# A change to a kernel

A Trainium2 kernel in raw Bass for eight cores. Each change is traced through the code before it is run; then its result is given, and at the end why.

## The inputs

From the reference program:

~~~python
kernel_name = 'mk_seq_postln_d1_jaxref_1024_ab2f21'
~~~

The reference program's inputs, by name, type and shape, before any split over the cores:

~~~text
L0_attn_x: float32 [4, 4096, 1024]
L0_attn_wq: float32 [1024, 1024]
L0_attn_wk: float32 [1024, 1024]
L0_attn_wv: float32 [1024, 1024]
L0_attn_wgq: float32 [1024, 512]
L0_attn_wgk: float32 [1024, 512]
L0_attn_wgv: float32 [1024, 512]
L0_attn_r_out_w: float32 [512, 1024]
L0_attn_gate_local_w: float32 [16, 64]
L0_attn_gate_remote_w: float32 [16, 64]
L0_attn_w_out: float32 [1024, 1024]
L0_ffn_router_w: float32 [8, 1024]
L0_ffn_router_b: float32 [8]
L0_ffn_lang_w: float32 [4, 1024]
L0_ffn_lang_b: float32 [4]
L0_ffn_w1: float32 [8, 1024, 4096]
L0_ffn_b1: float32 [8, 4096]
L0_ffn_w2: float32 [8, 4096, 1024]
L0_ffn_b2: float32 [8, 1024]
~~~

## The kernel

This version passes the check below. Parts that the changes do not touch are left out, as marked.

~~~python
from contextlib import ExitStack
import numpy as np
import ml_dtypes
import concourse.bass as bass
import concourse.mybir as mybir
from concourse.bass_utils import run_bass_kernel_spmd
F32 = mybir.dt.float32
BF16 = mybir.dt.bfloat16
I32 = mybir.dt.int32
AF = mybir.ActivationFunctionType
ALU = mybir.AluOpType
AX = mybir.AxisListType.X
BF16NP = ml_dtypes.bfloat16
D = 1024
# ... lines 15 to 17 left out
NE = 8
BT = 128
SG = 5
NSUB = BT // 128
NSLOT = NE * SG
NBLK = 2048 // BT
CAP = SG * BT
NUNIT = SG * NSUB
TB = 6 if (NUNIT - 1) % 2 == 0 else 4
FAR = 200000.0
XR = 8
PVG = ((0, 6), (6, 11), (11, 16))
NP0 = 60
# ... lines 31 to 37 left out
C_MB = C_VBH + NSLOT
C_TRI = C_MB + NE * NBLK
# ... lines 40 to 46 stand in the diff
    def din(name, shape, dt=F32):
        return nc.dram_tensor(name, shape, dt, kind="ExternalInput").ap()
# ... lines 49 to 52 left out
    identb_in = din("identb", [128, 128], BF16)
    poolw_in = din("poolw", [128, 126], BF16)
# ... lines 55 to 58 left out
    wq_in = din("wq", [128, 8192])
    wk_in = din("wk", [128, 8192])
    wv_in = din("wv", [128, 8192])
    wo_in = din("wo", [128, 8192])
    wgq_in = din("wgq", [128, 4096])
# ... lines 64 to 68 left out
    w1_in = din("w1", [NE, 4, 128, 8192])
    w2_in = din("w2", [NE, 4, 128, 8192])
    cst_in = din("cst", [128, NCST])
    tri_in = din("tri", [128, 256], BF16)
    tokid_in = din("tokid", [128, NT * 16], I32)
    out_ap = nc.dram_tensor("out", [2048, D], F32, kind="ExternalOutput").ap()
# ... lines 75 to 82 stand in the diff
            return es.enter_context(nc.sbuf_tensor(name, shape, dt))
        def sem(name):
            return es.enter_context(nc.semaphore(name))
        id_b = sb("id_b", [128, 128], BF16)
        cst = sb("cst_s", [128, NCST], F32)
# ... lines 88 to 97 left out
        W0 = sba("W0", [128, 8192], BF16)
        W1 = sba("W1", [128, 8192], BF16)
# ... lines 100 to 112 left out
        x1bb = sba("x1bb", [128, D], BF16)
# ... lines 114 to 117 left out
        poolw = sba("poolw_s", [128, 126], BF16)
# ... lines 119 to 124 left out
        ln_s = sba("ln_s", [128, 8], F32)
# ... lines 126 to 153 left out
        x1_tc = [x1_t0, x1_t1]
# ... lines 155 to 162 left out
        def sbf(name, shape, dt):
            return es_ffn.enter_context(nc.sbuf_tensor(name, shape, dt))
        w1A = sbf("w1A", [128, 4 * 8192], BF16)
# ... lines 166 to 176 left out
        hom = sbf("hom", [128, NSLOT], F32)
        esf = sbf("esf", [128, NSLOT], F32)
        bsf = sbf("bsf", [128, NSLOT], F32)
        usf = sbf("usf", [128, NSLOT], F32)
        t40 = sbf("t40", [128, NSLOT], F32)
        vb = sbf("vb", [128, NSLOT], F32)
        ess = sbf("ess", [128, NSLOT], F32)
# ... lines 184 to 190 stand in the diff
        fin320 = sbf("fin320", [128, 8 * NSLOT], F32)
        fin320b = sbf("fin320b", [128, 8 * NSLOT], F32)
        st2 = sbf("st2", [128, 32], F32)
        w2B = sbf("w2B", [128, 4 * 8192], BF16)
        hT = [sbf(f"hT{i}", [128, 32 * BT], BF16) for i in range(SG)]
        xg = [sbf(f"xg{i}", [128, D], BF16) for i in range(NUNIT)]
        xTs = [sbf(f"xTs{i}", [128, 8 * BT], BF16) for i in range(2)]
        b1s = [sbf(f"b1s{i}", [128, 32], F32) for i in range(SG)]
        b2s = sbf("b2s", [128, D], F32)
# ... lines 200 to 205 stand in the diff
        d_wq = sem("d_wq")
        d_wv = sem("d_wv")
        d_wgq = sem("d_wgq")
        d_wgk = sem("d_wgk")
        d_wgv = sem("d_wgv")
        d_wg = sem("d_wg")
        d_ro = sem("d_ro")
# ... lines 213 to 218 stand in the diff
        d_cast = sem("d_cast")
        d_wA = [sem(f"d_wA{i}") for i in range(4)]
# ... lines 221 to 227 stand in the diff
        d_y = [sem(f"d_y{i}") for i in range(2)]
        d_xr = [sem(f"d_xr{i}") for i in range(4)]
# ... lines 230 to 236 left out
        t_p = sem("t_p")
        t_gate = sem("t_gate")
        t_gq = sem("t_gq")
# ... lines 240 to 251 left out
        t_h = sem("t_h")
        t_s2 = sem("t_s2")
# ... lines 254 to 256 left out
        s_ex = sem("s_ex")
        s_sq = sem("s_sq")
# ... lines 259 to 264 stand in the diff
        s_gelu = sem("s_gelu")
        s_sq2 = sem("s_sq2")
# ... lines 267 to 269 left out
        v_own = sem("v_own")
# ... lines 271 to 297 left out
        v_y = sem("v_y")
        v_t = sem("v_t")
# ... lines 300 to 310 stand in the diff
                if 2 <= k < 10:
                    t.wait_ge(v_xt, k - 1)
                elif k >= 14:
                    t.wait_ge(v_xt, k - 3)
                for dc in range(8):
                    ins = t.transpose(bank[:, :].bitcast(BF16)[:, dc * 128:(dc + 1) * 128],
                                      xb[n % XR][:, dc * 128:(dc + 1) * 128], id_b[:, :])
# ... lines 318 to 329 left out
            def keys(G, first, mc, lo, n):
# ... lines 331 to 334 left out
                ins.then_inc(t_p, 1)
            def queries(G, first, dc, lo):
# ... lines 337 to 340 left out
                ins.then_inc(t_p, 1)
            def vals(G, first, pos, nh):
# ... lines 343 to 347 left out
                ins.then_inc(t_p, 1)
# ... lines 349 to 355 left out
            def lat_queries(m, p, lo):
# ... lines 357 to 359 left out
                ins.then_inc(t_gq, 1)
# ... lines 361 to 508 left out
            t.wait_ge(d_wk, 16)
# ... lines 510 to 517 left out
            t.wait_ge(d_wq, 16)
# ... lines 519 to 523 left out
            t.wait_ge(d_wv, 16)
# ... lines 525 to 530 left out
            t.wait_ge(v_p, NP0)
# ... lines 532 to 547 left out
            for kc in range(8):
                ins = t.matmul(PB[7][:, :], xpT2[:, kc * 128:(kc + 1) * 128],
# ... lines 550 to 555 stand in the diff
            t.wait_ge(d_ro, 16)
            latent(0)
            local(0)
            t.wait_ge(s_ex, 128)
            t.wait_ge(v_pvg, 24)
# ... lines 561 to 567 stand in the diff
                elif k == 1:
                    heads_transposed(7)
                elif k == 2:
                    router(6)
                elif k == 4:
                    out_proj(7)
                elif k == 11:
                    x1_transposed(7)
                elif k == 13:
                    router(7)
            for n in range(2):
                for mc in range(8):
# ... lines 580 to 598 stand in the diff
            local(1)
# ... lines 600 to 609 left out
            def transposed_tokens(s):
                for u in range(NSUB):
# ... lines 612 to 617 left out
                    for kc in range(8):
                        ins = t.transpose(bank[:, kc * 128:(kc + 1) * 128],
                                          xg[k][:, kc * 128:(kc + 1) * 128], id_b[:, :])
                    ins.then_inc(t_xT, 1)
            transposed_tokens(0)
            for g in range(NE):
                for j in range(SG):
                    s = g * SG + j
                    t.wait_ge(v_xT, NSUB * (s + 1))
# ... lines 627 to 633 stand in the diff
                            for fq in range(4):
                                f8 = 4 * (q % 2) + fq
                                for kc in range(8):
                                    ins = t.matmul(PB[q % 4][:, fq * 128:(fq + 1) * 128],
                                                   w1A[:, c * 8192 + (f8 * 8 + kc) * 128:
# ... lines 639 to 641 left out
                            ins.then_inc(t_h, 1)
                        if c == 1 and j + 1 < SG:
                            transposed_tokens(s + 1)
                for j in range(SG):
                    s = g * SG + j
                    t.wait_ge(s_gelu, 8 * (s + 1))
                    for u in range(NSUB):
# ... lines 649 to 652 left out
                        elif g >= 1:
                            t.wait_ge(v_y, 2 * i)
                        bank = 4 + 2 * (k % 2)
                        for c in range(4):
# ... lines 657 to 663 stand in the diff
                                    ins = t.matmul(PB[bank + nh][:, :],
                                                   hT[j][:, f * BT + u * 128: f * BT + u * 128 + 128],
                                                   w2B[:, c * 8192 + f8 * 1024 + nh * 512:
                                                       c * 8192 + f8 * 1024 + nh * 512 + 512],
                                                   start=(f == 0), stop=(f == 31))
                            ins.then_inc(t_s2, 1)
# ... lines 670 to 672 left out
        def vector_program(v):
# ... lines 674 to 679 left out
            v.memset(lp[:, :], 0.0).then_inc(v_init, 1)
# ... lines 681 to 687 stand in the diff
                pos = k % 10
                v.tensor_copy(xT[:, :].rearrange("p (k c) -> p k c", k=8)[:, :, pos * 128:(pos + 1) * 128],
                              bank[:, :].bitcast(BF16).rearrange("p (k c) -> p k c", k=8)).then_inc(v_xt, 1)
            def key_copy(G, mc, lo, n):
                v.wait_ge(t_p, G + 1)
                v.tensor_copy(KT[:, mc * 1280 + lo:mc * 1280 + lo + n], PB[G % 4][:, 0:n]).then_inc(v_p, 1)
            def query_copy(G, dc, n):
                v.wait_ge(t_p, G + 1)
                v.tensor_copy(QT[:, dc * 1024 + n * 512:dc * 1024 + (n + 1) * 512],
                              PB[G % 4][:, :]).then_inc(v_p, 1)
            def value_copy(G, pos, nh):
                v.wait_ge(t_p, G + 1)
# ... lines 700 to 702 left out
            def gate_values(own, b):
                v.wait_ge(s_gate, b + 1)
                v.tensor_scalar(gexp[:, :], gexp[:, :], 1.0, None, ALU.add).then_inc(v_own, 1)
# ... lines 706 to 842 left out
            def choices(own, b):
# ... lines 844 to 865 left out
                for k in range(3):
                    v.wait_ge(v_own, own)
                    v.tensor_tensor(cumx[:, 8 * k + 8:8 * k + 16], cumx[:, 8 * k:8 * k + 8],
                                    ohb[:, 8 * k:8 * k + 8], ALU.add).then_inc(v_own, 1)
                    own += 1
                v.wait_ge(v_own, own)
                v.tensor_tensor(cumb[:, :], cumx[:, 24:32], ohb[:, 24:32], ALU.add).then_inc(v_oh, 1)
# ... lines 873 to 878 left out
            def places(own, b):
                v.wait_ge(t_pos, b + 1)
                v.tensor_tensor(e8(posx), PB[7][:, 64:96].rearrange("p (t c) -> p t c", c=8),
                                cst[:, C_E2048:C_E2048 + 8].unsqueeze(1).to_broadcast((128, 4, 8)),
                                ALU.add).then_inc(v_pos, 1)
# ... lines 884 to 890 left out
                v.reduce_sum(vv3[:, :, 1], e8(rl), axis=AX).then_inc(v_own, 1)
# ... lines 892 to 933 left out
            for pos in range(10):
# ... lines 935 to 940 stand in the diff
            v.wait_ge(t_xp, 1)
# ... lines 942 to 945 left out
            for bank, dst, done, out in ((PB[6], GKbd, t_gk, v_gk), (PB[7], GVbd, t_gv, v_gv)):
# ... lines 947 to 996 left out
            v.tensor_tensor(mb[:, :].rearrange('p (e m) -> p e m', e=NE),
                            PB[7][:, 96:104].unsqueeze(2).to_broadcast((128, NE, NBLK)),
                            cst[:, C_MB:C_MB + NE * NBLK].rearrange('p (e m) -> p e m', e=NE), ALU.is_gt).then_inc(v_own, 1)
            own += 1
            v.wait_ge(v_own, own)
            v.reduce_sum(nb[:, :], mb[:, :].rearrange('p (e m) -> p e m', e=NE), axis=AX).then_inc(v_own, 1)
# ... lines 1003 to 1005 left out
            v.tensor_scalar(ov[:, :], nb[:, :], -float(SG), 0.0, ALU.add, ALU.max).then_inc(v_own, 1)
            own += 1
            v.wait_ge(v_own, own)
            v.tensor_scalar(fgr[:, :], hcap[:, :], -1.0, float(SG), ALU.mult, ALU.add).then_inc(v_own, 1)
            own += 1
            v.wait_ge(v_own, own)
            v.tensor_tensor(trim[:, :].rearrange('p (e m) -> p e m', e=NE),
                            ov[:, :].unsqueeze(1).to_broadcast((128, NE, NE)),
                            cst[:, C_TRI:C_TRI + NE * NE].rearrange('p (e m) -> p e m', e=NE), ALU.mult).then_inc(v_own, 1)
            own += 1
            v.wait_ge(v_own, own)
            v.reduce_sum(ovi[:, :], trim[:, :].rearrange('p (e m) -> p e m', e=NE), axis=AX).then_inc(v_own, 1)
            own += 1
            v.wait_ge(v_own, own)
            v.tensor_tensor(trim[:, :].rearrange('p (e m) -> p e m', e=NE),
                            fgr[:, :].unsqueeze(1).to_broadcast((128, NE, NE)),
                            cst[:, C_TRI:C_TRI + NE * NE].rearrange('p (e m) -> p e m', e=NE), ALU.mult).then_inc(v_own, 1)
            own += 1
            v.wait_ge(v_own, own)
            v.reduce_sum(fga[:, :], trim[:, :].rearrange('p (e m) -> p e m', e=NE), axis=AX).then_inc(v_own, 1)
# ... lines 1026 to 1028 left out
            v.tensor_scalar(fga[:, :], fga[:, :], -float(SG), None, ALU.add).then_inc(v_own, 1)
# ... lines 1030 to 1037 left out
            v.tensor_tensor(hom[:, :].rearrange('p (g j) -> p g j', g=NE),
                            nb[:, :].unsqueeze(2).to_broadcast((128, NE, SG)),
                            cst[:, C_J:C_J + NSLOT].rearrange('p (g j) -> p g j', g=NE), ALU.is_gt).then_inc(v_own, 1)
# ... lines 1041 to 1050 left out
            v.reduce_sum(esf[:, :], fin320[:, :].rearrange('p (s e) -> p s e', e=NE), axis=AX).then_inc(v_own, 1)
# ... lines 1052 to 1054 left out
            v.scalar_tensor_tensor(usf[:, :], esf[:, :], float(NE) - 0.5, fre[:, :], ALU.is_lt, ALU.mult).then_inc(v_own, 1)
            own += 1
            v.wait_ge(v_own, own)
            v.tensor_tensor(t40[:, :], esf[:, :], cst[:, C_G:C_G + NSLOT], ALU.subtract).then_inc(v_own, 1)
            own += 1
            v.wait_ge(v_own, own)
            v.tensor_tensor(t40[:, :], t40[:, :], usf[:, :], ALU.mult).then_inc(v_own, 1)
            own += 1
            v.wait_ge(v_own, own)
            v.tensor_tensor(ess[:, :], t40[:, :], cst[:, C_G:C_G + NSLOT], ALU.add).then_inc(v_own, 1)
            own += 1
            v.wait_ge(v_own, own)
            v.scalar_tensor_tensor(vb[:, :], esf[:, :], float(NBLK), fr[:, :], ALU.mult, ALU.add).then_inc(v_own, 1)
            own += 1
            v.wait_ge(v_own, own)
            v.scalar_tensor_tensor(vb[:, :], vb[:, :], SG - FAR, bsf[:, :], ALU.add, ALU.subtract).then_inc(v_own, 1)
            own += 1
            v.wait_ge(v_own, own)
            v.tensor_tensor(vb[:, :], vb[:, :], usf[:, :], ALU.mult).then_inc(v_own, 1)
            own += 1
            v.wait_ge(v_own, own)
            v.tensor_tensor(hom[:, :], hom[:, :], cst[:, C_VBH:C_VBH + NSLOT], ALU.mult).then_inc(v_own, 1)
            own += 1
            v.wait_ge(v_own, own)
            v.scalar_tensor_tensor(vb[:, :], vb[:, :], FAR, hom[:, :], ALU.add, ALU.add).then_inc(v_own, 1)
            own += 1
            v.wait_ge(v_own, own)
            v.tensor_scalar(vb[:, :], vb[:, :], float(BT), None, ALU.mult).then_inc(v_own, 1)
            own += 1
            v.wait_ge(v_own, own)
            for u in range(NSUB):
# ... lines 1086 to 1102 stand in the diff
                    i = s * NSUB + u
                    v.wait_ge(t_xT, i + 1)
                    if s >= 2:
                        v.wait_ge(t_h, 8 * (s - 1))
# ... lines 1107 to 1110 left out
            def answer_rows(own, lo):
# ... lines 1112 to 1121 left out
                v.reduce_sum(ev8, fin320[:, 0:56].rearrange("p (a b) -> p a b", a=8), axis=AX).then_inc(v_own, 1)
# ... lines 1123 to 1136 left out
                v.reduce_sum(ce8, fin320b[:, 0:64].rearrange("p (a b) -> p a b", a=8), axis=AX).then_inc(v_own, 1)
                own += 1
                v.wait_ge(v_own, own)
                v.scalar_tensor_tensor(ro8_, ce8, float(BT), r8, ALU.mult, ALU.add).then_inc(v_own, 1)
                own += 1
                v.wait_ge(v_own, own)
                v.tensor_scalar(ro8_, ro8_, -float(CAP), None, ALU.add).then_inc(v_own, 1)
# ... lines 1144 to 1159 left out
                v.tensor_tensor(d320, d320, cst[:, C_SB:C_SB + NSLOT].unsqueeze(1).to_broadcast((128, 8, NSLOT)),
                                ALU.add).then_inc(v_own, 1)
# ... lines 1162 to 1167 left out
                v.scalar_tensor_tensor(v8, ev8, float(CAP), r8, ALU.mult, ALU.add).then_inc(v_own, 1)
# ... lines 1169 to 1181 left out
            for g in range(NE):
                for j in range(SG):
                    s = g * SG + j
                    v.wait_ge(d_b1[j], 16 * (g + 1))
                    for q in range(8):
                        v.wait_ge(t_h, 8 * s + q + 1)
                        v.tensor_tensor(PB[q % 4][:, :].rearrange("p (f c) -> p f c", c=BT),
                                        PB[q % 4][:, :].rearrange("p (f c) -> p f c", c=BT),
                                        b1s[j][:, 4 * q:4 * q + 4].unsqueeze(2).to_broadcast((128, 4, BT)),
                                        ALU.add).then_inc(v_hb, 1)
                        if q == 3 and j + 1 < SG:
                            token_copy(s + 1)
                for k in range(NUNIT):
# ... lines 1195 to 1198 left out
                    v.wait_ge(t_s2, 4 * i + 4)
# ... lines 1200 to 1202 left out
                    for nh in range(2):
                        v.tensor_tensor(yst[i % 2][:, nh * 512:(nh + 1) * 512], PB[4 + 2 * (k % 2) + nh][:, :],
                                        b2s[:, nh * 512:(nh + 1) * 512], ALU.add).then_inc(v_y, 1)
                    if g == 0 and k < 4:
                        own = answer_rows(own, 8 * k)
            for i in range(NT):
# ... lines 1209 to 1214 left out
                v.scalar_tensor_tensor(xr, g1, pw[:, 2 * i:2 * i + 1], xr, ALU.mult, ALU.add).then_inc(v_own, 1)
# ... lines 1216 to 1225 left out
        def scalar_program(s):
            s.wait_ge(v_init, 7)
            def gate_exp(b):
# ... lines 1229 to 1231 left out
                s.activation(gexp[:, :], PB[4][:, 0:256], AF.Exp, scale=-1.0).then_inc(s_gate, 1)
            def lat_query_copy(m, p):
                z = 4 * m + p
                s.wait_ge(t_gq, z + 1)
                if z >= 4:
                    s.wait_ge(t_ls, z - 3)
                s.activation(GQT[:, p * 512:(p + 1) * 512], PB[p][:, :], AF.Identity).then_inc(s_gq, 1)
            def lat_exp(m, p):
# ... lines 1240 to 1243 left out
                s.activation(eP[z % 2][:, :], PB[4 + p % 2][:, :], AF.Exp, scale=0.125).then_inc(s_le, 1)
# ... lines 1245 to 1254 left out
            def norm(tc):
                s.wait_ge(v_nm1, tc + 1)
                s.activation(combT[:, :], x1_tc[tc % 2][:, :], AF.Square, bias=ln_s[:, 1:2],
                             accum_out=ln_s[:, 2:3]).then_inc(s_sq, 1)
                s.wait_ge(s_sq, tc + 1)
                s.activation(ln_s[:, 3:4], ln_s[:, 2:3], AF.Ln, scale=1.0 / 1024, bias=eps_c[:, :]).then_inc(s_ln, 1)
                s.wait_ge(s_ln, tc + 1)
# ... lines 1262 to 1267 stand in the diff
                s.wait_ge(t_x1t, 2 * tc + 2)
                s.activation(x1Tf[:, 512:1024], PB[6][:, :], AF.Identity).then_inc(s_x1t, 1)
# ... lines 1270 to 1276 left out
            def local(b):
                for u in range(128 * b, 128 * b + 128):
# ... lines 1279 to 1282 left out
                    s.activation(Pt[u % 4][:, :], PB[u % 3][:, 0:384], AF.Exp, scale=0.125).then_inc(s_ex, 1)
# ... lines 1284 to 1309 left out
            for sl in range(NSLOT):
                j = sl % SG
                if sl >= SG:
                    s.wait_ge(t_s2, 4 * NSUB * (sl - SG + 1))
                for q in range(8):
                    s.wait_ge(v_hb, 8 * sl + q + 1)
                    s.activation(hT[j][:, q * 4 * BT:(q + 1) * 4 * BT], PB[q % 4][:, :],
                                 AF.Gelu).then_inc(s_gelu, 1)
            for i in range(NT):
# ... lines 1319 to 1324 left out
                s.activation(st2[:, o + 3:o + 4], st2[:, o + 2:o + 3], AF.Ln, scale=1.0 / 1024,
                             bias=eps_c[:, :]).then_inc(s_ln2, 1)
                s.wait_ge(s_ln2, i + 1)
                s.activation(st2[:, o + 4:o + 5], st2[:, o + 3:o + 4], AF.Exp, scale=-0.5).then_inc(s_rsd2, 1)
                s.wait_ge(v_nmr, i + 1)
                s.activation(xr, xr, AF.Identity, scale=st2[:, o + 4:o + 5],
                             bias=st2[:, o + 5:o + 6]).then_inc(s_out, 1)
        def gpsimd_program(g):
            bc_list = g.to_reg(NE * 2048 - 1)
# ... lines 1334 to 1340 stand in the diff
                if n in (8, 9):
                    g.wait_ge(t_xt, n - 7)
                elif n >= 10:
# ... lines 1344 to 1354 stand in the diff
            for n in range(4, 10):
                x_load(n)
            g.dma_start(W1[:, :], wq_in).then_inc(d_wq, 16)
# ... lines 1358 to 1361 left out
            g.dma_start(wgv_t[:, :], wgv_in).then_inc(d_wgv, 16)
            g.dma_start(ro_t[:, :], ro_in).then_inc(d_ro, 16)
# ... lines 1364 to 1388 stand in the diff
                    if n >= 1:
                        g.wait_ge(d_ids, 16 * n)
# ... lines 1391 to 1418 stand in the diff
                for k in range(NUNIT):
                    sl, u = gr * SG + k // NSUB, k % NSUB
                    if gr >= 1:
# ... lines 1422 to 1431 stand in the diff
                                         bass.IndirectOffsetOnAxis(ap=idg[k][:, 0:1], axis=0),
                                         bounds_check=bc_tok, oob_is_err=False).then_inc(d_xg[k], 16)
            def first_biases(gr):
                for j in range(SG):
                    sl = gr * SG + j
                    if gr >= 1:
                        g.wait_ge(v_hb, 8 * (sl - SG + 1))
                    g.indirect_dma_start(b1s[j][:, :], None, b1_in,
                                         bass.IndirectOffsetOnAxis(ap=b1i[:, sl:sl + 1], axis=0),
                                         bounds_check=bc_b1, oob_is_err=False).then_inc(d_b1[j], 16)
            def second_bias(sl):
                if sl >= 1:
                    g.wait_ge(v_y, 2 * NSUB * sl)
# ... lines 1445 to 1463 stand in the diff
                g.memset(idg[k][:, :], 0).then_inc(g_own, 1)
            g.wait_ge(g_own, NUNIT)
# ... lines 1466 to 1487 stand in the diff
            for i in range(NT):
                if i >= 8:
                    g.wait_ge(v_t, i - 7)
                for k in range(2):
                    g.indirect_dma_start(w2B[:, :].bitcast(F32)[:, (i % 8) * 2048 + k * 1024:(i % 8) * 2048 + k * 1024 + 1024],
                                         None, ys,
# ... lines 1494 to 1501 stand in the diff
            y.dma_start(lrb[:, :], lrb_in).then_inc(d_const, 16)
            y.dma_start(cst[:, :], cst_in).then_inc(d_const, 16)
            y.dma_start(tri[:, :], tri_in).then_inc(d_const, 16)
            y.dma_start(tokid[:, :], tokid_in).then_inc(d_const, 16)
            y.dma_start(maskT[:, :], mask_in).then_inc(d_const, 16)
            y.dma_start(latmask[:, :], latmask_in).then_inc(d_const, 16)
            y.wait_ge(v_init, 2)
# ... lines 1509 to 1543 stand in the diff
                    elif c == 3:
                        for q in range(4):
                            y.dma_start(w1A[:, :].bitcast(F32)[:, q * 4096:(q + 1) * 4096]
                                        .rearrange("p (t d) -> p t d", t=4),
                                        x1s[4 * q:4 * q + 4, :, :].rearrange("t p d -> p t d")).then_inc(d_xr[q], 16)
# ... lines 1549 to 1555 stand in the diff
                    y.dma_start(ys[(gr * SG + k // NSUB) * BT + (k % NSUB) * 128:
                                   (gr * SG + k // NSUB) * BT + (k % NSUB) * 128 + 128, :],
                                yst[i % 2][:, :]).then_inc(d_y[i % 2], 16)
            for i in range(NT):
                y.wait_ge(s_out, i + 1)
                y.dma_start(out_ap[i * 128:(i + 1) * 128, :],
                            w1A[:, :].bitcast(F32)[:, i * 1024:(i + 1) * 1024]).then_inc(d_out[i % 2], 16)
# ... lines 1563 to 1571 left out
def _build_cst():
    m = np.zeros((128, NCST), np.float32)
    e, sl = np.arange(NE), np.arange(NSLOT)
# ... lines 1575 to 1577 left out
    m[:, C_J:C_J + NSLOT] = sl % SG
    m[:, C_G:C_G + NSLOT] = sl // SG
    m[:, C_VBH:C_VBH + NSLOT] = (sl // SG) * NBLK + sl % SG - FAR
    m[:, C_MB:C_MB + NE * NBLK] = np.tile(np.arange(NBLK) * BT, NE)
    m[:, C_TRI:C_TRI + NE * NE] = np.tril(np.ones((NE, NE))).reshape(-1)
    m[:, C_SB:C_SB + NSLOT] = sl * BT
# ... lines 1584 to 1589 stand in the diff
    q = np.arange(128)[None, :]
# ... lines 1591 to 1595 left out
    return np.concatenate(m, axis=1).astype(BF16NP)
# ... lines 1597 to 1601 left out
def kernel(L0_attn_x, L0_attn_wq, L0_attn_wk, L0_attn_wv, L0_attn_wgq, L0_attn_wgk,
# ... lines 1603 to 1614 left out
    poolw = np.zeros((128, 126), np.float32)
# ... lines 1616 to 1653 left out
        own = x[b, half * 2048:(half + 1) * 2048]
# ... lines 1655 to 1670 left out
~~~

## The check

Each version is built for the chip and then run in the instruction-level simulator with its race detector on. The run must end, and the outputs must be finite and agree with the reference within bounds. A version can fail by a data race, a semaphore race, a deadlock, NaN or inf, wrong values, a read of memory that it has not written, or a refusal by the build. The simulator fills memory that was never written with NaN and refuses most reads of bytes that still belong to an earlier tile. The race detector takes semaphore waits and drains, with what follows from them, as order. Queue order serves between TensorE's matmuls and transposes, except in the row-tile case below; on another engine it does not order a compute instruction's write after an earlier compute instruction's read, whatever the distance. It also counts as data races, when nothing orders them, two engines on one PSUM bank and 32-partition quadrant, reads included; two matmuls from different row tiles of one tiling mode into one bank and quadrant; and two Pool instructions in which different Q7 cores both read or both write the same 16 partitions, the cores being counted from each operand's start partition. A wait on an engine's compute instruction covers its earlier compute instructions. Most reads of SBUF or PSUM bytes last written under another tensor's name are refused, padding included.

## Change 1, to the kernel above

~~~diff
--- before.py
+++ after.py
@@ -40,7 +40,8 @@
 C_SB = C_TRI + NE * NE
 C_P = C_SB + NSLOT
 C_M2048 = C_P + NSUB
-NCST = C_M2048 + 7
+C_P4 = C_M2048 + 7
+NCST = C_P4 + 1
 def build_program():
     nc = bass.Bass("TRN2", target_bir_lowering=False)
     es = ExitStack()
@@ -75,8 +76,12 @@
     x1s = nc.dram_tensor("x1s", [NT, 128, D], F32).ap()
     x1b = nc.dram_tensor("x1b", [2048, D], BF16).ap()
     idtab = nc.dram_tensor("idtab", [NE * 2048, 16], I32).ap()
-    w1s = nc.dram_tensor("w1s", [NE * 4 * 128, 8192], BF16).ap()
-    w2s = nc.dram_tensor("w2s", [NE * 4 * 128, 8192], BF16).ap()
+    w1s = nc.dram_tensor("w1s", [NE * 2 * 128, 8192], BF16).ap()
+    w2s = nc.dram_tensor("w2s", [NE * 2 * 128, 8192], BF16).ap()
+    wk_s = nc.dram_tensor("wk_s", [128, 8192], BF16).ap()
+    wq_s = nc.dram_tensor("wq_s", [128, 8192], BF16).ap()
+    wv_s = nc.dram_tensor("wv_s", [128, 8192], BF16).ap()
+    wgq_s = nc.dram_tensor("wgq_s", [128, 4096], BF16).ap()
     ys = nc.dram_tensor("ys", [NSLOT * BT, D], F32).ap()
     with es:
         def sb(name, shape, dt):
@@ -184,7 +189,8 @@
         xi = sbf("xi", [128, NSLOT * NSUB], I32)
         b1i = sbf("b1i", [128, NSLOT], I32)
         b2i = sbf("b2i", [128, NSLOT], I32)
-        wi = sbf("wi", [128, 4 * NSLOT], I32)
+        wi = sbf("wi", [128, 2 * NSLOT], I32)
+        wf = sbf("wf", [128, 8 * NSLOT], I32)
         yi = sbf("yi", [128, 2 * NT], I32)
         frb = sbf("frb", [128, NSLOT], F32)
         fin8 = sbf("fin8", [128, 40], F32)
@@ -200,6 +206,7 @@
         idg = [sbf(f"idg{i}", [128, 16], I32) for i in range(NUNIT)]
         yst = [sbf(f"yst{i}", [128, D], F32) for i in range(2)]
         es_ffn.close()
+        d_id = sem("d_ident")
         d_const = sem("d_const")
         d_xb = [sem(f"d_xb{i}") for i in range(XR)]
         d_wk = sem("d_wk")
@@ -213,6 +220,14 @@
         d_wo = sem("d_wo")
         d_xre = [sem("d_xre0"), sem("d_xre1")]
         d_x1 = sem("d_x1")
+        d_wks = sem("d_wks")
+        d_wqs = sem("d_wqs")
+        d_wvs = sem("d_wvs")
+        d_wgqs = sem("d_wgqs")
+        d_wk2 = sem("d_wk2")
+        d_wq2 = sem("d_wq2")
+        d_wv2 = sem("d_wv2")
+        d_wgq2 = sem("d_wgq2")
         d_x1b = sem("d_x1b")
         d_idz = sem("d_idz")
         d_ids = sem("d_ids")
@@ -221,7 +236,7 @@
         d_wB = [sem(f"d_wB{i}") for i in range(4)]
         d_fA = [sem(f"d_fA{i}") for i in range(4)]
         d_fB = [sem(f"d_fB{i}") for i in range(4)]
-        d_id = [sem(f"d_id{i}") for i in range(NUNIT)]
+        d_idg = [sem(f"d_idg{i}") for i in range(NUNIT)]
         d_xg = [sem(f"d_xg{i}") for i in range(NUNIT)]
         d_b1 = [sem(f"d_b1_{i}") for i in range(SG)]
         d_b2 = sem("d_b2")
@@ -259,6 +274,7 @@
         s_ln = sem("s_ln")
         s_rsd = sem("s_rsd")
         s_x1 = sem("s_x1")
+        s_x1b = sem("s_x1b")
         s_x1t = sem("s_x1t")
         s_e4 = sem("s_e4")
         s_e8 = sem("s_e8")
@@ -300,11 +316,10 @@
         v_nm = sem("v_nm")
         v_nmr = sem("v_nmr")
         g_own = sem("g_own")
-        g_x1b = sem("g_x1b")
         def ring(T):
             return (T + 2) % 10
         def tensor_program(t):
-            t.wait_ge(d_const, 16 * 11)
+            t.wait_ge(d_id, 32)
             def x_transposes(k, n):
                 t.wait_ge(d_xb[n % XR], 16 * (n // XR + 1))
                 bank = PB[4 + k % 2] if k < 10 else PB[(k - 10) % 4]
@@ -550,6 +565,7 @@
                                wgv_t[:, kc * 512:(kc + 1) * 512], start=(kc == 0), stop=(kc == 7))
             ins.then_inc(t_gv, 1)
             t.wait_ge(d_wgq, 16)
+            t.wait_ge(d_const, 16 * 9)
             t.wait_ge(v_gk, 1)
             t.wait_ge(v_gv, 1)
             t.wait_ge(s_gate, 1)
@@ -561,7 +577,7 @@
             for k in range(10, 18):
                 x_transposes(k, k + 24)
             t.wait_ge(v_xt, 18)
-            t.wait_ge(d_wk, 32)
+            t.wait_ge(d_wk2, 16)
             def last_tiles(k):
                 if k == 0:
                     x1_transposed(6)
@@ -580,19 +596,19 @@
                     keys(G, NP0, mc, 512 * n, 512)
                     last_tiles(G - NP0)
                     G += 1
-            t.wait_ge(d_wq, 32)
+            t.wait_ge(d_wq2, 16)
             for n in range(2):
                 for dc in range(8):
                     queries(G, NP0, dc, 512 * n)
                     G += 1
-            t.wait_ge(d_wv, 32)
+            t.wait_ge(d_wv2, 16)
             for pos in range(8):
                 for nh in range(2):
                     vals(G, NP0, pos, nh)
                     G += 1
             t.wait_ge(v_p, NP1)
             gates()
-            t.wait_ge(d_wgq, 32)
+            t.wait_ge(d_wgq2, 16)
             t.wait_ge(s_gate, 2)
             t.wait_ge(v_lg, 8)
             latent(1)
@@ -627,7 +643,7 @@
                     for c in range(4):
                         t.wait_ge(d_wA[c], 16 * (g + 1))
                         if j >= 1:
-                            t.wait_ge(d_fA[c], 16 * ((SG - 1) * g + j))
+                            t.wait_ge(d_fA[c], (64 if c < 2 else 16) * ((SG - 1) * g + j))
                         for q in (2 * c, 2 * c + 1):
                             if 8 * s + q >= 4:
                                 t.wait_ge(s_gelu, 8 * s + q - 3)
@@ -657,7 +673,7 @@
                             if u == 0:
                                 t.wait_ge(d_wB[c], 16 * (g + 1))
                                 if j >= 1:
-                                    t.wait_ge(d_fB[c], 16 * ((SG - 1) * g + j))
+                                    t.wait_ge(d_fB[c], (64 if c < 2 else 16) * ((SG - 1) * g + j))
                             for f8 in range(8):
                                 f = 8 * c + f8
                                 for nh in range(2):
@@ -681,7 +697,6 @@
             v.memset(V[:, :], 1.0).then_inc(v_init, 1)
             v.wait_ge(v_init, 7)
             v.wait_ge(d_idz, 16)
-            v.wait_ge(d_const, 16 * 11)
             def x_copy(k):
                 v.wait_ge(t_xt, k + 1)
                 bank = PB[4 + k % 2] if k < 10 else PB[(k - 10) % 4]
@@ -935,6 +950,7 @@
                 for nh in range(2):
                     value_copy(G, pos, nh)
                     G += 1
+            v.wait_ge(d_const, 16 * 9)
             v.wait_ge(t_pool, 32)
             v.tensor_copy(xpb[0:64, :], PS[0:64, 3072:4096]).then_inc(v_xp, 1)
             own = gate_values(own, 0)
@@ -1086,17 +1102,22 @@
                 v.tensor_scalar(xi[:, u * NSLOT:(u + 1) * NSLOT], vb[:, :], cst[:, C_P + u:C_P + u + 1], None, ALU.add)
             v.tensor_copy(b2i[:, :], ess[:, :])
             v.tensor_scalar(b1i[:, :], ess[:, :], 128.0, cst[:, C_P:C_P + 1], ALU.mult, ALU.add)
-            v.tensor_scalar(t40[:, :], ess[:, :], 512.0, -FAR, ALU.mult, ALU.add).then_inc(v_own, 1)
-            own += 1
-            v.wait_ge(v_own, own)
-            v.tensor_tensor(t40[:, :], t40[:, :], usf[:, :], ALU.mult).then_inc(v_own, 1)
-            own += 1
-            v.wait_ge(v_own, own)
-            v.tensor_scalar(t40[:, :], t40[:, :], cst[:, C_P:C_P + 1], FAR, ALU.add, ALU.add).then_inc(v_own, 1)
-            own += 1
-            v.wait_ge(v_own, own)
-            for c in range(4):
-                ins = v.tensor_scalar(wi[:, c * NSLOT:(c + 1) * NSLOT], t40[:, :], 128.0 * c, None, ALU.add)
+            v.tensor_scalar(t40[:, :], ess[:, :], 256.0, -FAR, ALU.mult, ALU.add)
+            v.tensor_scalar(vb[:, :], ess[:, :], 2048.0, -FAR, ALU.mult, ALU.add).then_inc(v_own, 1)
+            own += 1
+            v.wait_ge(v_own, own)
+            v.tensor_tensor(t40[:, :], t40[:, :], usf[:, :], ALU.mult)
+            v.tensor_tensor(vb[:, :], vb[:, :], usf[:, :], ALU.mult).then_inc(v_own, 1)
+            own += 1
+            v.wait_ge(v_own, own)
+            v.tensor_scalar(t40[:, :], t40[:, :], cst[:, C_P:C_P + 1], FAR, ALU.add, ALU.add)
+            v.tensor_scalar(vb[:, :], vb[:, :], cst[:, C_P4:C_P4 + 1], FAR, ALU.add, ALU.add).then_inc(v_own, 1)
+            own += 1
+            v.wait_ge(v_own, own)
+            for c in range(2):
+                v.tensor_scalar(wi[:, c * NSLOT:(c + 1) * NSLOT], t40[:, :], 128.0 * c, None, ALU.add)
+            for k in range(8):
+                ins = v.tensor_scalar(wf[:, k * NSLOT:(k + 1) * NSLOT], vb[:, :], 512.0 * (k // 4) + k % 4, None, ALU.add)
             ins.then_inc(v_tab, 1)
             def token_copy(s):
                 for u in range(NSUB):
@@ -1262,6 +1283,10 @@
                 s.activation(ln_s[:, 4:5], ln_s[:, 3:4], AF.Exp, scale=-0.5).then_inc(s_rsd, 1)
             def normed(tc):
                 s.wait_ge(v_nmr1, tc + 1)
+                if tc >= 1:
+                    s.wait_ge(d_x1b, 16 * tc)
+                s.activation(x1bb[:, :], x1_tc[tc % 2][:, :], AF.Identity, scale=ln_s[:, 4:5],
+                             bias=ln_s[:, 5:6]).then_inc(s_x1b, 1)
                 s.activation(x1_tc[tc % 2][:, :], x1_tc[tc % 2][:, :], AF.Identity, scale=ln_s[:, 4:5],
                              bias=ln_s[:, 5:6]).then_inc(s_x1, 1)
             def x1_copy(tc):
@@ -1334,7 +1359,8 @@
             bc_tok = g.to_reg(2047)
             bc_b1 = g.to_reg(NE * 128 - 1)
             bc_b2 = g.to_reg(NE - 1)
-            bc_w = g.to_reg(NE * 512 - 1)
+            bc_w = g.to_reg(NE * 256 - 1)
+            bc_wf = g.to_reg(NE * 2048 - 1)
             bc_y = g.to_reg(NSLOT * BT - 1)
             def x_load(n):
                 i = n if n < 34 else n - 24
@@ -1344,11 +1370,17 @@
                     g.wait_ge(t_pool, n - 9)
                 g.dma_start(xb[n % XR][:, :], x_comb[i, :, :]).then_inc(d_xb[n % XR], 16)
             def cast(i):
-                src, dst = (w1_in, w1s) if (i // 4) % 2 == 0 else (w2_in, w2s)
-                e, c = i // 8, i % 4
-                r = (4 * e + c) * 128
+                src, dst = (w1_in, w1s) if i % 2 == 0 else (w2_in, w2s)
+                e, c = i // 4, (i // 2) % 2
+                r = (2 * e + c) * 128
+                if i >= 2:
+                    g.wait_ge(d_cast, 16 * (i - 1))
                 g.dma_start(dst[r:r + 128, :].rearrange("p (a b) -> (p a) b", b=2048),
-                            src[e, c, :, :].rearrange("p (a b) -> (p a) b", b=2048)).then_inc(d_cast, 16)
+                            src[e, 2 + c, :, :].rearrange("p (a b) -> (p a) b", b=2048)).then_inc(d_cast, 16)
+            def own_first(gr, c):
+                g.dma_start(w1A[:, c * 8192:(c + 1) * 8192], w1_in[gr, c, :, :]).then_inc(d_wA[c], 16)
+            def own_second(gr, c):
+                g.dma_start(w2B[:, c * 8192:(c + 1) * 8192], w2_in[gr, c, :, :]).then_inc(d_wB[c], 16)
             for n in range(4):
                 x_load(n)
             g.dma_start(W0[:, :], wk_in).then_inc(d_wk, 16)
@@ -1364,25 +1396,16 @@
             for n in range(18, 30):
                 x_load(n)
             g.wait_ge(t_p, 24)
+            g.wait_ge(d_wks, 16)
             g.dma_start(W0[:, :], wv_in).then_inc(d_wv, 16)
             for n in range(30, 34):
                 x_load(n)
             g.wait_ge(t_p, 40)
+            g.wait_ge(d_wqs, 16)
             g.dma_start(W1[:, 0:4096], wgq_in).then_inc(d_wgq, 16)
             g.dma_start(wo_t[:, :], wo_in).then_inc(d_wo, 16)
             for n in range(34, 42):
                 x_load(n)
-            for i in range(0, 3):
-                cast(i)
-            g.wait_ge(t_p, NP0)
-            g.dma_start(W0[:, :], wk_in).then_inc(d_wk, 16)
-            g.wait_ge(t_gq, 8)
-            g.dma_start(W1[:, :], wq_in).then_inc(d_wq, 16)
-            def x1_low(tc):
-                g.wait_ge(s_x1, tc + 1)
-                if tc >= 1:
-                    g.wait_ge(d_x1b, 16 * tc)
-                g.tensor_copy(x1bb[:, :], x1_tc[tc % 2][:, :]).then_inc(g_x1b, 1)
             def scatter(b):
                 g.wait_ge(v_vi, b + 1)
                 for n in range(8 * b, 8 * b + 8):
@@ -1391,28 +1414,19 @@
                     g.indirect_dma_start(idtab, bass.IndirectOffsetOnAxis(ap=vi[:, n:n + 1], axis=0),
                                          tokid[:, (n // 2) * 16:(n // 2) * 16 + 16], None,
                                          bounds_check=bc_list, oob_is_err=False).then_inc(d_ids, 16)
-            for i in range(3, 6):
+            for i in range(0, 9):
                 cast(i)
-            for tc in range(8):
-                x1_low(tc)
-                cast(6 + tc)
-                if tc == 4:
-                    scatter(0)
-            g.wait_ge(t_p, NP0 + 16)
-            g.dma_start(W0[:, :], wv_in).then_inc(d_wv, 16)
-            g.wait_ge(t_p, NP0 + 32)
-            g.dma_start(W1[:, 0:4096], wgq_in).then_inc(d_wgq, 16)
-            for i in range(14, 20):
+            scatter(0)
+            for i in range(9, 18):
                 cast(i)
-            for tc in range(8, 16):
-                x1_low(tc)
-                for i in range(20 + 5 * (tc - 8), min(64, 20 + 5 * (tc - 8) + 5)):
-                    cast(i)
-                if tc == 8:
-                    scatter(1)
-                if tc == 12:
-                    scatter(2)
-            for i in range(60, 64):
+            scatter(1)
+            for i in range(18, 23):
+                cast(i)
+            scatter(2)
+            g.wait_ge(t_gq, 16)
+            own_first(0, 0)
+            own_first(0, 1)
+            for i in range(23, 26):
                 cast(i)
             scatter(3)
             def ids(gr):
@@ -1422,10 +1436,10 @@
                         g.wait_ge(d_xg[k], 16 * gr)
                     g.indirect_dma_start(idg[k][:, :], None, idtab,
                                          bass.IndirectOffsetOnAxis(ap=xi[:, u * NSLOT + sl:u * NSLOT + sl + 1], axis=0),
-                                         bounds_check=bc_list, oob_is_err=False).then_inc(d_id[k], 16)
+                                         bounds_check=bc_list, oob_is_err=False).then_inc(d_idg[k], 16)
             def tokens(gr):
                 for k in range(NUNIT):
-                    g.wait_ge(d_id[k], 16 * (gr + 1))
+                    g.wait_ge(d_idg[k], 16 * (gr + 1))
                     if gr >= 1:
                         g.wait_ge(t_xT, (gr - 1) * NUNIT + k + 1)
                     g.indirect_dma_start(xg[k][:, :], None, x1b,
@@ -1445,19 +1459,38 @@
                 g.indirect_dma_start(b2s[:, :], None, b2_in,
                                      bass.IndirectOffsetOnAxis(ap=b2i[:, sl:sl + 1], axis=0),
                                      bounds_check=bc_b2, oob_is_err=False).then_inc(d_b2, 16)
+            w1_rows = w1_in.rearrange("e c p (q b) -> (e c p q) b", b=2048)
+            w2_rows = w2_in.rearrange("e c p (q b) -> (e c p q) b", b=2048)
             def first_weights(sl):
                 for c in range(4):
                     g.wait_ge(t_h, 8 * (sl - 1) + 2 * (c + 1))
-                    g.indirect_dma_start(w1A[:, c * 8192:(c + 1) * 8192], None, w1s,
-                                         bass.IndirectOffsetOnAxis(ap=wi[:, c * NSLOT + sl:c * NSLOT + sl + 1], axis=0),
-                                         bounds_check=bc_w, oob_is_err=False).then_inc(d_fA[c], 16)
+                    if c < 2:
+                        for k in range(4):
+                            n = (4 * c + k) * NSLOT + sl
+                            g.indirect_dma_start(w1A[:, c * 8192 + k * 2048:c * 8192 + (k + 1) * 2048], None, w1_rows,
+                                                 bass.IndirectOffsetOnAxis(ap=wf[:, n:n + 1], axis=0),
+                                                 bounds_check=bc_wf, oob_is_err=False).then_inc(d_fA[c], 16)
+                    else:
+                        n = (c - 2) * NSLOT + sl
+                        g.indirect_dma_start(w1A[:, c * 8192:(c + 1) * 8192], None, w1s,
+                                             bass.IndirectOffsetOnAxis(ap=wi[:, n:n + 1], axis=0),
+                                             bounds_check=bc_w, oob_is_err=False).then_inc(d_fA[c], 16)
             def second_weights(sl):
                 for c in range(4):
                     g.wait_ge(t_s2, 4 * NSUB * (sl - 1) + 4 * (NSUB - 1) + c + 1)
-                    g.indirect_dma_start(w2B[:, c * 8192:(c + 1) * 8192], None, w2s,
-                                         bass.IndirectOffsetOnAxis(ap=wi[:, c * NSLOT + sl:c * NSLOT + sl + 1], axis=0),
-                                         bounds_check=bc_w, oob_is_err=False).then_inc(d_fB[c], 16)
+                    if c < 2:
+                        for k in range(4):
+                            n = (4 * c + k) * NSLOT + sl
+                            g.indirect_dma_start(w2B[:, c * 8192 + k * 2048:c * 8192 + (k + 1) * 2048], None, w2_rows,
+                                                 bass.IndirectOffsetOnAxis(ap=wf[:, n:n + 1], axis=0),
+                                                 bounds_check=bc_wf, oob_is_err=False).then_inc(d_fB[c], 16)
+                    else:
+                        n = (c - 2) * NSLOT + sl
+                        g.indirect_dma_start(w2B[:, c * 8192:(c + 1) * 8192], None, w2s,
+                                             bass.IndirectOffsetOnAxis(ap=wi[:, n:n + 1], axis=0),
+                                             bounds_check=bc_w, oob_is_err=False).then_inc(d_fB[c], 16)
             g.wait_ge(v_tab, 1)
+            own_second(0, 0)
             g.wait_ge(d_ids, 32 * NT)
             g.wait_ge(d_x1b, 16 * NT)
             for k in range(NUNIT):
@@ -1466,22 +1499,31 @@
             ids(0)
             tokens(0)
             first_biases(0)
-            g.wait_ge(d_cast, 16 * 64)
+            own_second(0, 1)
+            for i in range(26, 32):
+                cast(i)
+            g.wait_ge(d_cast, 16 * 32)
             for gr in range(NE):
+                if gr >= 1:
+                    for c in range(2):
+                        own_second(gr, c)
                 for j in range(1, SG):
                     first_weights(gr * SG + j)
+                last = gr * SG + SG - 1
+                if gr + 1 < NE:
+                    ids(gr + 1)
+                    for c in range(2):
+                        g.wait_ge(t_h, 8 * last + 2 * (c + 1))
+                        own_first(gr + 1, c)
+                    tokens(gr + 1)
                 for j in range(SG):
                     sl = gr * SG + j
                     second_bias(sl)
-                    if gr + 1 < NE:
-                        if j == 0:
-                            first_biases(gr + 1)
-                        elif j == 1:
-                            ids(gr + 1)
-                        elif j == 2:
-                            tokens(gr + 1)
                     if j + 1 < SG:
                         second_weights(sl + 1)
+                    elif gr + 1 < NE:
+                        first_biases(gr + 1)
+                        g.wait_ge(t_s2, 4 * NSUB * last + 4 * (NSUB - 1) + 2)
             g.wait_ge(d_y[0], 16 * (NE * NUNIT // 2))
             g.wait_ge(d_y[1], 16 * (NE * NUNIT // 2))
             g.wait_ge(v_yi, 4)
@@ -1494,8 +1536,8 @@
                                          bass.IndirectOffsetOnAxis(ap=yi[:, 2 * i + k:2 * i + k + 1], axis=0),
                                          bounds_check=bc_y, oob_is_err=False).then_inc(d_g[i % 8], 16)
         def sync_program(y):
-            y.dma_start(id_b[:, :], identb_in).then_inc(d_const, 16)
-            y.dma_start(poolw[:, :], poolw_in).then_inc(d_const, 16)
+            y.dma_start(id_b[:, :], identb_in).then_inc(d_id, 16)
+            y.dma_start(poolw[:, :], poolw_in).then_inc(d_id, 16)
             y.dma_start(id_f[:, :], ident_in).then_inc(d_const, 16)
             y.dma_start(onesbd[:, :], onesbd_in).then_inc(d_const, 16)
             y.dma_start(lrw[:, :], lrw_in).then_inc(d_const, 16)
@@ -1509,35 +1551,57 @@
             y.dma_start(idtab.rearrange("(p a) c -> p (a c)", p=128),
                         KT[:, :].bitcast(I32)[:, 0:2048]).then_inc(d_idz, 16)
             y.dma_start(x1_tc[0][:, :], x_comb[2, :, :]).then_inc(d_xre[0], 16)
+            y.wait_ge(d_wk, 16)
+            y.dma_start(wk_s, W0[:, :]).then_inc(d_wks, 16)
+            y.wait_ge(d_wq, 16)
+            y.dma_start(wq_s, W1[:, :]).then_inc(d_wqs, 16)
+            y.wait_ge(d_wv, 16)
+            y.dma_start(wv_s, W0[:, :]).then_inc(d_wvs, 16)
+            y.wait_ge(d_wgq, 16)
+            y.dma_start(wgq_s, W1[:, 0:4096]).then_inc(d_wgqs, 16)
+            y.wait_ge(t_p, NP0)
+            y.wait_ge(d_wks, 16)
+            y.wait_ge(d_wvs, 16)
+            y.dma_start(W0[:, :], wk_s).then_inc(d_wk2, 16)
             y.wait_ge(t_gv, 1)
             y.dma_start(x1_tc[1][:, :], x_comb[3, :, :]).then_inc(d_xre[1], 16)
+            y.wait_ge(t_gq, 8)
+            y.wait_ge(d_wqs, 16)
+            y.wait_ge(d_wgqs, 16)
+            y.dma_start(W1[:, :], wq_s).then_inc(d_wq2, 16)
             for tc in range(NT):
+                if tc == 8:
+                    y.wait_ge(t_p, NP0 + 16)
+                    y.dma_start(W0[:, :], wv_s).then_inc(d_wv2, 16)
+                    y.wait_ge(t_p, NP0 + 32)
+                    y.dma_start(W1[:, 0:4096], wgq_s).then_inc(d_wgq2, 16)
                 y.wait_ge(s_x1, tc + 1)
                 y.dma_start(x1s[tc, :, :], x1_tc[tc % 2][:, :]).then_inc(d_x1, 16)
-                y.wait_ge(g_x1b, tc + 1)
+                y.wait_ge(s_x1b, tc + 1)
                 y.dma_start(x1b[tc * 128:(tc + 1) * 128, :], x1bb[:, :]).then_inc(d_x1b, 16)
                 if tc + 2 < NT:
                     y.wait_ge(t_x1t, 2 * tc + 2)
                     y.wait_ge(d_x1, 16 * (tc + 1))
                     y.dma_start(x1_tc[tc % 2][:, :], x_comb[4 + tc, :, :]).then_inc(d_xre[tc % 2], 16)
             def own_first(gr, c):
-                r = (4 * gr + c) * 128
+                r = (2 * gr + c - 2) * 128
                 y.dma_start(w1A[:, c * 8192:(c + 1) * 8192], w1s[r:r + 128, :]).then_inc(d_wA[c], 16)
             def own_second(gr, c):
-                r = (4 * gr + c) * 128
+                r = (2 * gr + c - 2) * 128
                 y.dma_start(w2B[:, c * 8192:(c + 1) * 8192], w2s[r:r + 128, :]).then_inc(d_wB[c], 16)
-            y.wait_ge(d_cast, 16 * 64)
+            y.wait_ge(d_cast, 16 * 4)
             y.wait_ge(t_gq, 16)
-            for c in range(4):
+            for c in (2, 3):
                 own_first(0, c)
             y.wait_ge(v_tab, 1)
             y.wait_ge(d_x1, 16 * NT)
             y.wait_ge(d_x1b, 16 * NT)
-            for c in range(4):
+            for c in (2, 3):
                 own_second(0, c)
+            y.wait_ge(d_cast, 16 * 32)
             for gr in range(NE):
                 last = gr * SG + SG - 1
-                for c in range(4):
+                for c in (2, 3):
                     y.wait_ge(t_h, 8 * last + 2 * (c + 1))
                     if gr + 1 < NE:
                         own_first(gr + 1, c)
@@ -1549,7 +1613,7 @@
                 for k in range(NUNIT):
                     i = gr * NUNIT + k
                     if k == NUNIT - 1 and gr + 1 < NE:
-                        for c in range(4):
+                        for c in (2, 3):
                             y.wait_ge(t_s2, 4 * i + c + 1)
                             own_second(gr + 1, c)
                     y.wait_ge(v_y, 2 * i + 2)
@@ -1584,6 +1648,7 @@
     for u in range(NSUB):
         m[:, C_P + u] = np.arange(128) + 128 * u
     m[:, C_M2048:C_M2048 + 7] = 2048 * np.arange(1, 8)
+    m[:, C_P4] = 4 * np.arange(128)
     return m
 def _build_mask(half):
     kp = np.arange(128)[:, None]
~~~

### Trace

1. Hunks in the diff's order.
- Constants: `C_P4`, one more column of `cst`.
- DRAM: `w1s`/`w2s` halved; `wk_s`, `wq_s`, `wv_s`, `wgq_s` added.
- `wi` shrinks, `wf` is new; semaphores `d_id`, `d_wks`..`d_wgq2`, `s_x1b` added; `d_idg` renamed; `g_x1b` removed.
- TensorE: start wait becomes `d_id` 32, with `d_const` 16*9 later; second weight passes wait on `d_wk2`, `d_wq2`, `d_wv2`, `d_wgq2`; `d_fA`/`d_fB` count 64 for c < 2.
- VectorE: `d_const` wait moved; index code rewritten with `vb` reused.
- ScalarE: `normed` also writes `x1bb`.
- Pool: `cast` throttled, 32 casts; `x1_low` removed; own loads for c < 2; indirect loads from `w1_rows`/`w2_rows`; loop order changed.
- SP: ident and pool loads on `d_id`; weight spill and reload; own loads only for c in (2, 3).

2. Do the constant semaphores still add up? The old count was 11 on `d_const`; `id_b` and `poolw` move to `d_id`, so 2*16 = 32 there and 9*16 on `d_const`. Both waits are on totals. The first x transposes read only `id_b`, and pooling reads `poolw`, both after `t.wait_ge(d_id, 32)`. VectorE's `x_copy`, `key_copy` and `query_copy` name no constant. `gate_values` comes after `v.wait_ge(d_const, 16 * 9)`. Pool's use of `tokid` follows `v_vi`, produced after VectorE's wait. Closed for the printed lines.

3. Weight spills: can Pool overwrite W0 while SP still reads it? SP waits `d_wk` 16, then stores W0 to `wk_s`. Pool waits `t_p` 24 and `d_wks` 16 before loading wv into W0. W1 likewise has `d_wqs` before wgq. SP reloads W0 after `t_p` 60, `d_wks` and `d_wvs`; W1 after `t_gq` 8, `d_wqs` and `d_wgqs`. Each DRAM copy is read only after its store's full count. This ordering holds.

4. Can the reload at `tc == 8` deadlock? SP gets there after tile 7, which needs `t_x1t` 16. `x1_transposed(7)` is issued at k == 11 of the second keys, which of SP's weight reloads wait only on `d_wk2`, started before the loop. Then `t_p` 76 releases wv and `t_p` 92 releases wgq, both before TensorE's waits on `d_wv2` and `d_wgq2`. No cycle is seen.

5. ScalarE `normed(tc)`. First trip, tc = 0: wait `v_nmr1` 1, then
`s.activation(x1bb[:, :], x1_tc[tc % 2][:, :], ...).then_inc(s_x1b, 1)`
reads `x1_t0`, followed at once by
`s.activation(x1_tc[tc % 2][:, :], x1_tc[tc % 2][:, :], ...).then_inc(s_x1, 1)`
which writes `x1_t0`. Is anything between them? No `s.wait_ge(s_x1b, ...)` is printed; the only waits stand before the first activation. The check states that queue order on an engine other than TensorE does not order a write after an earlier read. For tc = 8 the pair repeats on `x1_t0` with `d_x1b` 128 waited beforehand, and for tc = 15 on `x1_t1` with 240. Neither wait covers the first activation of the same trip. The read of the whole tile and its overwrite are therefore unordered in all 16 trips. This is a data race.

6. `x1bb` itself: is its rewrite safe? For tc >= 1, `s.wait_ge(d_x1b, 16 * tc)` covers the previous store, and SP stores only after `s_x1b` tc + 1. That buffer is ordered.

7. VectorE index code. `v.tensor_scalar(xi[:, u * NSLOT:(u + 1) * NSLOT], vb[:, :], ...)` reads `vb` with NSUB = 1. Then `b2i`, `b1i` and `t40` are written without increment or wait, and `v.tensor_scalar(vb[:, :], ess[:, :], 2048.0, -FAR, ...)` writes `vb`. The old code left `vb` alone after `xi`. Nothing waits between the read and the new write, so this is a second write after an unordered read. The following pairs of `t40` and `vb` are separated by `v.wait_ge(v_own, own)`, whose increment on the `vb` instruction also covers the earlier `t40` one.

8. Index values. `wf` = 2048e + 4p + 512c + k % 4 for k // 4 = c; the row view `(e c p q) b` gives 2048 rows per e, 512 per chunk, 4 per partition. Row and column quarter agree; unused slots hold about 200000, above `bc_wf` 16383. `wi` = 256e + p + 128c matches `r = (2 * e + c) * 128`. The values are right.

9. `d_fA` counts: four loads of 16 make 64 per slot for c < 2, and TensorE waits on 64 times the slot count. The next slot's loads wait for `t_h` of the preceding slot, so no wait is met by a partial sum of another slot.

10. `cast` throttle: at i = 2, casts 0 and 1 are in flight and `g.wait_ge(d_cast, 16)` can be met by either. At i = 17 the wait is 256 with 272 issued. The Trainium skill's DMA page says DMAs in flight on one semaphore can fill each other's counts and that completion is not FIFO per issuing engine. SP's `y.wait_ge(d_cast, 16 * 4)` has the same weakness: once `d_cast` reaches 48, Pool may issue cast 4, whose increments can help meet 64 while cast 3 is unfinished. This is a possible semaphore race, and it stands earlier in Pool's program than the routing. Whether the detector separates increments of one Pool queue is not stated.

11. Pool's earlier `own_first(0, 0)`, after `scatter(2)` and `t_gq` 16, and `own_second(0, 0)`, after `v_tab` without `d_x1`, depend on the memory overlay. Those allocation lines are left out, so nothing is claimed.

12. Pool's group loop: first weights, next ids and tokens, then second weights. `first_biases(gr + 1)` is issued only after the last `second_weights`; `v_hb` for the current group is complete by then. `own_second(gr + 1, 0)` follows a wait of `t_s2` 4*last + 2, and SP takes chunks 2 and 3 under its own waits. No cycle appears in the printed lines.

13. Weighing: the ScalarE overwrite in step 5 breaks a rule the check states outright, on every schedule, and the `vb` overwrite in step 7 does the same. The `d_cast` waits of step 10 are the rival: they come earlier in time, but depend on how increments from one queue are treated. The forecast is a data race, first on `x1_tc` in `normed`.

Verdict before the run: it fails with a data race (chance of passing: 4 in 100).

### Result

The version failed with a semaphore race.

~~~text
SemaphoreRace: Pool (I-24160) waits for semaphore $133 d_cast >= 16, which can be met by Pool (I-24158) (incremented it to 16) and also by Pool (I-24159) (incremented it to 32): on hardware the wait may pass after either.
~~~

## Trying a fix

Step 10 found it: `g.wait_ge(d_cast, 16 * (i - 1))` at i = 2 is I-24160 on $133, which cast 0 (I-24158) or cast 1 (I-24159) can meet. Each throttle wait must count every issued cast; waiting per pair does. The unordered overwrites of steps 5 and 7 get waits too.

~~~diff
--- before.py
+++ after.py
@@ -1102,5 +1102,7 @@
                 v.tensor_scalar(xi[:, u * NSLOT:(u + 1) * NSLOT], vb[:, :], cst[:, C_P + u:C_P + u + 1], None, ALU.add)
             v.tensor_copy(b2i[:, :], ess[:, :])
-            v.tensor_scalar(b1i[:, :], ess[:, :], 128.0, cst[:, C_P:C_P + 1], ALU.mult, ALU.add)
+            v.tensor_scalar(b1i[:, :], ess[:, :], 128.0, cst[:, C_P:C_P + 1], ALU.mult, ALU.add).then_inc(v_own, 1)
+            own += 1
+            v.wait_ge(v_own, own)
             v.tensor_scalar(t40[:, :], ess[:, :], 256.0, -FAR, ALU.mult, ALU.add)
             v.tensor_scalar(vb[:, :], ess[:, :], 2048.0, -FAR, ALU.mult, ALU.add).then_inc(v_own, 1)
@@ -1288,4 +1290,5 @@
                 s.activation(x1bb[:, :], x1_tc[tc % 2][:, :], AF.Identity, scale=ln_s[:, 4:5],
                              bias=ln_s[:, 5:6]).then_inc(s_x1b, 1)
+                s.wait_ge(s_x1b, tc + 1)
                 s.activation(x1_tc[tc % 2][:, :], x1_tc[tc % 2][:, :], AF.Identity, scale=ln_s[:, 4:5],
                              bias=ln_s[:, 5:6]).then_inc(s_x1, 1)
@@ -1374,6 +1377,6 @@
                 e, c = i // 4, (i // 2) % 2
                 r = (2 * e + c) * 128
-                if i >= 2:
-                    g.wait_ge(d_cast, 16 * (i - 1))
+                if i >= 2 and i % 2 == 0:
+                    g.wait_ge(d_cast, 16 * i)
                 g.dma_start(dst[r:r + 128, :].rearrange("p (a b) -> (p a) b", b=2048),
                             src[e, 2 + c, :, :].rearrange("p (a b) -> (p a) b", b=2048)).then_inc(d_cast, 16)
~~~

At most two casts stay in flight, and every `d_cast` wait counts whole pairs. Cast 4 follows Pool's wait for 64, so it cannot meet SP's 64 early. The added waits on `s_x1b` and `v_own` count instructions already issued, so they cannot block, and no semaphore is added. The remaining risk is the left-out memory overlay under Pool's early `own_first(0, 0)` and `own_second(0, 0)`, which the first message may have hidden. Chance of passing: 72 in 100.

The patched version passed the check.

The run confirms that the patched version passes the check; it was not run on a chip. Waiting per pair cures the fault, but a new cast no longer overlaps the second one of the pair before it. "Each throttle wait must count every issued cast" holds only for one shared semaphore; one per in-flight slot would also do. The waits on `s_x1b` and `v_own` were not tested alone, so their need is not proven.

## Why change 1 failed

A wait for a partial total is sound only if no DMA outside the counted ones can supply part of it. The check fails a version for a semaphore race, and the Trainium skill's DMA page gives the reason: DMAs in flight on one semaphore can fill each other's counts. Before the change `d_cast` was waited on only for its full total, `16 * 64`, so no increment outside a wait's count existed.

On a chip the reported wait only throttles: no data depends on cast 0 there. SP's `y.wait_ge(d_cast, 16 * 4)` is different. Parts of casts 2, 3 and 4 could make up 64 before cast 2 lands, and `own_first(0, 3)` reads cast 2's rows. That is a possible hazard by the DMA page, not run; in the patched version cast 4 is issued only after casts 0 to 3 have landed, which removes it.

The trace in hindsight. Step 10 had the cause, then called it only possible because the detector's treatment of one queue "is not stated". The check lists a semaphore race as a failure of its own, the DMA page that step 10 cites makes no exception for DMAs of one issuing engine, and step 10 itself noted that this wait precedes the routing. Step 13 nevertheless ranked it behind step 5.

Steps 5 and 7 declared data races on `x1_tc` and `vb`. The check's printed wording supports both readings, but no printed run reports either. The patched version puts a wait at both places together with the cast repair, so its pass does not show whether either overwrite alone would have been reported. The certainty of step 13, "on every schedule", went further than the runs bear out.

To carry over. When a change waits for a partial total of DMAs on one semaphore, list every DMA that can be in flight before each wait passes, those that another engine issues included; if a DMA that the wait does not have to count can supply part of it, treat it as a semaphore race even when one queue issues them all.
